# A change to a kernel

A Trainium2 kernel in raw Bass. Each change is traced through the code before it is run; then its result is given, and at the end why.

## The inputs

The reference program's inputs, by name, type and shape:

~~~text
L0_attn_x: float32 [8, 512, 128]
L0_attn_wq: float32 [128, 128]
L0_attn_bq: float32 [128]
L0_attn_wk: float32 [128, 128]
L0_attn_bk: float32 [128]
L0_attn_wv: float32 [128, 128]
L0_attn_bv: float32 [128]
L0_attn_wp: float32 [128, 128]
L0_attn_bp: float32 [128]
L0_ffn_weight: float32 [128, 128]
L0_ffn_bias: float32 [128]
~~~

## The kernel

This version passes the check below. Parts that the changes do not touch are left out, as marked.

~~~python
from contextlib import ExitStack
import numpy as np
import concourse.bass as bass
from concourse import mybir
F32 = mybir.dt.float32
F32R = mybir.dt.float32r
BF16 = mybir.dt.bfloat16
U32 = mybir.dt.uint32
ALU = mybir.AluOpType
ACT = mybir.ActivationFunctionType
X = mybir.AxisListType.X
P = 128
# ... lines 13 to 15 left out
LN_EPS = 1e-5
N_HEAD = 16
MAGIC = 1.5 * 2.0 ** 20
# ... lines 19 to 25 stand in the diff
    NP = H // 2
    NG = H // 4
    SLOTS = 10
    NB = C // BLOCK
    VW = 32
    assert C == P and D == 8 and NT == 4 and NG == 4 and B % 2 == 0
    q_dram = nc.dram_tensor("q_parts", (3, D, 2 * NP, T), F32).ap()
    k_dram = nc.dram_tensor("k_parts", (2, D, 2 * NP, T), F32).ap()
    with ExitStack() as ctx:
        def sb(name, shape, dt=F32):
            return ctx.enter_context(nc.sbuf_tensor(name, shape, dt))
        def ps(name, shape):
            return ctx.enter_context(nc.psum_tensor(name, shape, F32))
        def sem(name):
            return ctx.enter_context(nc.semaphore(name))
        tab = sb("tab", [P, 2 * T + 2 * P])
        cos, sin = tab[:, 0:T], tab[:, T:2 * T]
        ident = tab[:, 2 * T:2 * T + P]
# ... lines 44 to 51 stand in the diff
        half4 = sb("half4", [P, NT])
# ... lines 53 to 60 stand in the diff
        qs = [sb(f"qs{i}", [P, NP, T], F32R) for i in range(2)]
        ks = [sb(f"ks{i}", [P, NP, 2, T], F32R) for i in range(2)]
        val = [sb(f"val{i}", [P, NT, H, VW]) for i in range(2)]
        negmax = sb("negmax", [P, 2, 2, 2, NT])
        maxrow = sb("maxrow", [16, 2, P], F32R)
        prob = [sb(f"prob{i}", [P, SLOTS, T]) for i in range(2)]
# ... lines 67 to 85 left out
        x2 = sb("x2", [P, NT, P])
        max_ps = [ps(f"max_ps{i}", [P, T]) for i in range(3)]
        exp_ps = [ps(f"exp_ps{i}", [P, T]) for i in range(2)]
        val_ps = ps("val_ps", [P, T])
# ... lines 90 to 96 stand in the diff
        parts_out = [sem("q_parts_out"), sem("k_parts_out")]
        q_stacked = sem("q_stacked")
        k_stacked = sem("k_stacked")
        maxrow_in = sem("maxrow_in")
        stored = sem("stored")
        cleared_stacks = sem("cleared_stacks")
        ones_set = sem("ones_set")
        constants_set = sem("constants_set")
        masks_cast = sem("masks_cast")
# ... lines 106 to 111 stand in the diff
        max_full = sem("max_full")
        max_done = sem("max_done")
        exp_full = sem("exp_full")
# ... lines 115 to 142 left out
        nmr2_done = sem("nmr2_done")
        x2_done = sem("x2_done")
        block = ctx.enter_context(nc.Block())
# ... lines 146 to 172 stand in the diff
            return not is_at(b, B - 2, B - 1)
        def misc_order(b):
            first, last = is_at(b, 0), is_at(b, B - 1)
            order = []
            for (g, k), what in MISC:
                if what in FRONT and not has_front(b) or last and (what == "v" or what == "max" and g == NG - 1):
                    continue
                if what == "linear" and is_at(b, 1):
                    continue
                if first and (what in BACK or what == "y" and g == 0):
                    if what == "y_back":
                        order.append(((g, k), "weights"))
                    continue
                order.append(((g, k), what))
            return order
# ... lines 188 to 196 stand in the diff
            def emptied(self, eng):
                eng.wait_ge(self.free, self.before + 1)
# ... lines 199 to 226 stand in the diff
                sp.dma_start(qs[par][64 * s + 32:64 * s + 33, 2 * g:2 * g + 2, :].bitcast(F32),
                             maxrow[8 * s:8 * s + 8, g % 2, :].bitcast(F32)).then_inc(maxrow_in, 16)
        def load_residual(sp, b):
            if not (is_at(b, 0)):
                sp.wait_ge(mv1_done, b)
# ... lines 232 to 251 stand in the diff
                    part = r if which == 0 else 0
                    src = dram[part:part + 2, :, NP * s:NP * s + NP, :].rearrange("r d p t -> (r d) p t")
                    if which == 0:
                        sp.dma_start(qs[par][rows, :, :].bitcast(F32), src).then_inc(q_stacked, 16)
                    else:
                        sp.dma_start(ks[par][rows, :, s, :].bitcast(F32), src).then_inc(k_stacked, 16)
                if which == 0:
                    m = 64 * s + 32
                    sp.dma_start(qs[par][m:m + 1, :, :].bitcast(F32),
                                 ks[par][m + 8:m + 9, :, s, :].bitcast(F32)).then_inc(q_stacked, 16)
        def stack_ones(sp, par):
            sp.wait_ge(ones_set, 1)
# ... lines 264 to 306 stand in the diff
                body(i, 0)
                body(i + 1, 1)
            body(B - 2, 0)
            body(B - 1, 1)
# ... lines 311 to 317 stand in the diff
                use.take(pe)
# ... lines 319 to 331 stand in the diff
                    last = nc.tensor.matmul(use.ps[:, i * P:(i + 1) * P], source[:, i * P:(i + 1) * P],
                                            weights, start=True, stop=True)
                last.then_inc(use.full, 1)
# ... lines 335 to 340 stand in the diff
                if not (isinstance(n, int) and n < ago):
                    pe.wait_ge(max_done, n - ago + 1)
                if u < 4:
                    parts = [(u, 3, 0)]
                    diagonal, mask = bank[:, 3 * P:T], causal_bf[:, 0, :]
# ... lines 346 to 360 left out
            def softmax_bank(b, g, k, par):
                n = NG * SLOTS * b + SLOTS * g + k
                if k == 0:
                    pe.wait_ge(maxrow_in, 32 * (NG * b + g + 1))
# ... lines 365 to 372 left out
                for c, j, at in parts:
                    p, s = head(g, c)
                    last = nc.tensor.matmul(exp_ps[k % 2][:, at:at + T - j * P],
                                            ks[par][:, p, s, j * P:(j + 1) * P],
                                            qs[par][:, p, j * P:T], start=True, stop=True)
                last.then_inc(exp_full, 1)
            def value_part(b, g, j, par):
# ... lines 380 to 383 left out
                for c in range(4):
# ... lines 385 to 392 left out
                    last = nc.tensor.matmul(val_ps[32 * c:32 * c + VW, j * P:T],
                                            val[par][:, j, 4 * g + c, :], pr, start=j == 0, stop=j == 2,
                                            skip_group_check=True)
                if j == 2:
                    last.then_inc(val_full, 1)
            def turn_max(b, g, use):
                pe.wait_ge(max_done, SLOTS * (NG * b + g + 1))
                use.take(pe)
                nc.tensor.transpose(use.ps[0:16, 0:P], negmax[:, g % 2, :, :, :].rearrange("p s q i -> p (s q i)"),
                                    ident).then_inc(use.full, 1)
            def turn_y(b, g, use):
                pe.wait_ge(y_copied, NG * b + g + 1)
# ... lines 405 to 414 left out
            def linear(use, turned):
                turned.emptied(pe)
                token_rows(use, backT, fwT[:, :])
            def turn_weights(use):
                pe.wait_ge(fw_step, 12)
# ... lines 420 to 439 stand in the diff
                first = is_at(b, 0)
                order = dict(misc_order(b))
                for g in range(NG):
                    for k in range(SLOTS):
                        softmax_bank(b, g, k, par)
# ... lines 445 to 448 left out
                        if k in (0, 2, 4, 6) and not (first and g == 0):
# ... lines 450 to 452 left out
                            else:
                                value_part(b, g - 1, j, par)
                        what = order.get((g, k))
                        if what == "max":
                            turn_max(*((b, g + 1) if g < NG - 1 else (b + 1, 0)), misc_use(b, what, g))
# ... lines 458 to 469 stand in the diff
                            turn_y_back(misc_use(b, "y_back"), misc_use(b, "y", 0))
                        if what == "project":
                            project_out(misc_use(b, "project"), misc_use(b, "y_back"))
                        if what == "xd":
                            turn_xd(b - 1, misc_use(b, "xd"))
# ... lines 475 to 488 left out
            project_out(TAIL["project"], TAIL["y_back"])
            turn_xd(B - 1, TAIL["xd"])
            linear(TAIL["linear"], TAIL["xd"])
        @block.scalar
        def _(act):
# ... lines 494 to 503 stand in the diff
                use.filled(act)
                if not (is_at(b, 0) and g == 0):
                    act.wait_ge(maxrow_in, 32 * n)
                nc.scalar.activation(maxrow[:, g % 2, :], use.ps[0:16, 0:P], ACT.Copy).then_inc(use.free, 1)
            def exponentials(b, g, k):
                n = NG * SLOTS * b + SLOTS * g + k
                act.wait_ge(exp_full, n + 1)
                if k == 0 and not (is_at(b, 0) and g < 2):
                    act.wait_ge(val_full, NG * b + g - 1)
                nc.scalar.activation(prob[g % 2][:, k, :], exp_ps[k % 2][:, :], ACT.Exp,
                                     scale=EXP_SCALE).then_inc(exp_done, 1)
            def copy_y(b, g):
                n = NG * b + g
                act.wait_ge(val_full, n + 1)
                nc.scalar.activation(y_raw[:, g % 2, :], val_ps[:, :], ACT.Copy).then_inc(y_copied, 1)
            def norm(b, which, h, i, ready, done):
                if i == 0:
                    act.wait_ge(ready, b + 1)
                one = nc.scalar.activation(h[:, i, :], h[:, i, :], ACT.Identity,
                                           bias=nmr[:, which, i:i + 1], scale=rstd[:, which, i:i + 1])
                if i == NT - 1:
                    one.then_inc(done, 1)
            act.dma_start(tab[:, 2 * T:], tables[:, 2 * T:]).then_inc(first_in, 16)
# ... lines 527 to 541 stand in the diff
                    for k in range(SLOTS):
                        exponentials(b, g, k)
                        if order.get((g, k)) == "max":
                            if g < NG - 1:
                                max_rows(b, g + 1, misc_use(b, "max", g))
                            else:
                                max_rows(b + 1, 0, misc_use(b, "max", g))
# ... lines 549 to 556 stand in the diff
                                split_hi(b + 2, 1)
                        if is_at(b, 0):
                            if (g, k) == ACT_AT["y_back"]:
                                copy_misc(misc_use(b, "y_back"), fwT[:, :], P)
# ... lines 561 to 582 left out
            copy_misc(TAIL["xd"], backT[:, :])
            for i in range(NT):
                norm(B - 1, 1, x2, i, nmr2_done, x2_done)
        @block.vector
# ... lines 587 to 604 stand in the diff
                V.tensor_tensor(val[par][:, :, :, 0:D],
                                use.ps[:, :].rearrange("p (i h d) -> p i h d", i=NT, d=D), bias,
                                ALU.add).then_inc(use.free, 1)
            def row_maxima(b, g, u):
                dve.wait_ge(max_full, SLOTS * NG * b + SLOTS * g + u + 1)
                bank, _ = max_bank(g, u)
# ... lines 611 to 613 left out
                if u < 4:
                    p, h = u // 2, u % 2
                    reduce(nm[:, h, p, 3:4], bank[:, :]).then_inc(max_done, 1)
                elif u < 8:
                    p, h = (u - 4) // 2, u % 2
                    reduce(nm[:, h, p, 2:3], bank[:, 0:3 * P])
                    reduce(nm[:, h, p, 0:1], bank[:, 3 * P:T]).then_inc(max_done, 1)
# ... lines 621 to 623 left out
            def norm_y(b, g, use):
                use.filled(dve)
                src = use.ps[:, :].rearrange("p (i c w) -> p i c w", i=NT, w=VW)
                V.reciprocal(rden[:, :, :], src[:, :, :, D]).then_inc(rden_set, 1)
                dve.wait_ge(rden_set, NG * b + g + 1)
                r = rden[:, :, :].rearrange("p i (c a) -> p i c a", a=1).broadcast_to([P, NT, 4, D])
                V.tensor_tensor(y_tok[:, :, 4 * g:4 * g + 4, :], src[:, :, :, 0:D], r, ALU.mult)\
                    .then_inc(use.free, 1)
# ... lines 632 to 639 stand in the diff
                use.emptied(dve)
                for i in range(NT):
                    last = V.bn_stats(stats[:, which, i, :], h[:, i, :])
                last.then_inc(st_done, 1)
            def moments(b, which, st_done, mv_done):
                ready = b + 1
# ... lines 646 to 652 stand in the diff
                last.then_inc(mv_done, 1)
            def shift(b, which, rstd_done, done):
                dve.wait_ge(rstd_done, b + 1)
                V.scalar_tensor_tensor(nmr[:, which, :], mv[:, which, :, 0], -1.0, rstd[:, which, :],
                                       ALU.mult, ALU.mult).then_inc(done, 1)
            def block_scales(b):
# ... lines 659 to 665 left out
                V.reciprocal(mxi[:, :], mxs[:, :]).then_inc(mxi_done, 1)
            def binades(b):
# ... lines 668 to 670 left out
            def magic(b):
# ... lines 672 to 675 left out
            def lower(b):
# ... lines 677 to 679 left out
            def quantize_weights():
# ... lines 681 to 694 left out
                step(8, V.scalar_tensor_tensor(r, m, -MAGIC, r, ALU.mult, ALU.add))
                step(9, V.scalar_tensor_tensor(o, m, MAGIC_ODD, a, ALU.mult, ALU.add))
                step(10, V.scalar_tensor_tensor(o, m, -MAGIC_ODD, o, ALU.mult, ALU.add))
                step(11, V.tensor_tensor(o, o, r, ALU.min))
                step(12, V.tensor_tensor(o, o, spread(scl), ALU.mult))
# ... lines 700 to 711 stand in the diff
            for u in range(SLOTS):
                row_maxima(0, 1, u)
            def body(b, par):
                first, last = is_at(b, 0), is_at(b, B - 1)
                order = dict(misc_order(b))
                for g in range(NG):
                    for k in range(SLOTS):
                        if g < 2:
                            row_maxima(b, g + 2, k)
                        elif not last:
                            row_maxima(b + 1, g - 2, k)
# ... lines 723 to 731 stand in the diff
                            add_residual(b - 1, misc_use(b, "project"), x1, x_res, xb_done)
                        if what == "linear":
                            add_residual(b - 2, misc_use(b, "linear"), x2, x1_bias, x1b_done)
                        if not first:
                            if (g, k) == DVE_AT["stats1"]:
# ... lines 737 to 776 left out
            add_residual(B - 1, TAIL["linear"], x2, x1_bias, x1b_done)
            row_stats(B - 1, TAIL["linear"], 1, x2, st2_done)
            moments(B - 1, 1, st2_done, mv2_done)
            shift(B - 1, 1, rstd2_done, nmr2_done)
        @block.gpsimd
# ... lines 782 to 796 stand in the diff
                if not isinstance(n, int):
                    gp.reg_mov(ready_reg, ready)
                    ready = gp.snap(ready_reg)
                gp.wait_ge(masks_cast, 3)
                gp.wait_ge(exp_done, ready)
                pr = prob[g % 2]
                if m < 2:
                    at, pattern = pr[:, 2 * m:2 * m + 2, 0:P], [[0, 2], [1, P]]
                elif m < 4:
                    at, pattern = pr[:, 2 * m:2 * m + 2, 0:2 * P], [[0, 2], [0, 2], [1, P]]
                else:
                    at = pr[:, 8:10, :].rearrange("p j (w c) -> p (j w) c", c=2 * P)[:, :, 0:P]
# ... lines 809 to 811 left out
            def bias_residual(b):
                gp.wait_ge(res_loaded, 16 * (b + 1))
                if not (is_at(b, 0)):
                    gp.wait_ge(mv1_done, b)
                bias = brow[:, 1, :].rearrange("p (a c) -> p a c", a=1).broadcast_to([P, NT, P])
                G.tensor_tensor(x_res[:, :, :], x_res[:, :, :], bias, ALU.add).then_inc(xb_done, 1)
            def deviation(b, which, ready, mid, done):
                gp.wait_ge(ready, b + 1)
                G.tensor_tensor(vpe[:, which, :], mv[:, which, :, 1], eps4[:, :], ALU.add).then_inc(mid, 1)
                gp.wait_ge(mid, b + 1)
                G.tensor_tensor(rstd[:, which, :], vpe[:, which, :], half4[:, :], ALU.pow).then_inc(done, 1)
            def over_scales(b):
                gp.wait_ge(mxi_done, b + 1)
                inv = mxi[:, :].rearrange("p (n a) -> p n a", a=1).broadcast_to([P, NT * NB, BLOCK])
                G.tensor_tensor(xq[:, :, :], x1[:, :, :].rearrange("p i (n c) -> p (i n) c", c=BLOCK), inv,
                                ALU.mult).then_inc(xq_done, 1)
            def bias_x1(b):
                gp.wait_ge(x1_done, b + 1)
                if not (is_at(b, 0)):
                    gp.wait_ge(mv2_done, b)
                bias = brow[:, 2, :].rearrange("p (a c) -> p a c", a=1).broadcast_to([P, NT, P])
                G.tensor_tensor(x1_bias[:, :, :], x1[:, :, :], bias, ALU.add).then_inc(x1b_done, 1)
            def round_add(b, odd):
                gp.wait_ge(mag_done, b + 1)
                G.tensor_tensor(rnd[:, odd, :, :], xq[:, :, :], mag[:, odd, :, :], ALU.add).then_inc(add_done, 1)
            def round_sub(b, odd):
                gp.wait_ge(add_done, 2 * b + 1 + odd)
                G.tensor_tensor(rnd[:, odd, :, :], rnd[:, odd, :, :], mag[:, odd, :, :], ALU.subtract)\
                    .then_inc(rnd_done if odd else even_done, 1)
            def dequantize(b):
                gp.wait_ge(min_done, b + 1)
                s = mxs[:, :].rearrange("p (n a) -> p n a", a=1).broadcast_to([P, NT * NB, BLOCK])
                G.tensor_tensor(rnd[:, 1, :, :], rnd[:, 0, :, :], s, ALU.mult).then_inc(xd_done, 1)
            G.memset(qs[0][:, :, :].bitcast(F32), 0.0).then_inc(cleared_stacks, 1)
# ... lines 846 to 852 stand in the diff
            gp.wait_ge(first_in, 16 * N_FIRST)
# ... lines 854 to 867 stand in the diff
            def body(b, par):
                for g in range(NG):
                    for k in range(SLOTS):
                        if k % 2 == 1:
# ... lines 872 to 884 stand in the diff
                            if (g, k) == POOL_AT["deviation1"]:
                                deviation(b - 1, 0, mv1_done, vpe1_done, rstd1_done)
                            if (g, k) == POOL_AT["over_scales"]:
                                over_scales(b - 1)
                            if (g, k) == POOL_AT["add_even"]:
# ... lines 890 to 920 left out
def constants(T, C):
    D = C // N_HEAD
    half = D // 2
    i = np.arange(half, dtype=np.float32)
# ... lines 925 to 933 stand in the diff
def kernel(L0_attn_x, L0_attn_wq, L0_attn_bq, L0_attn_wk, L0_attn_bk, L0_attn_wv, L0_attn_bv, L0_attn_wp,
           L0_attn_bp, L0_ffn_weight, L0_ffn_bias):
    import concourse.bacc as bacc
    from concourse.bass_utils import run_bass_kernel_spmd
# ... lines 938 to 954 stand in the diff
           for n, a in arrays.items()]
    out = nc.dram_tensor("y", (B, T, C), F32, kind="ExternalOutput").ap()
    build_layer(nc, *aps, out)
    r = run_bass_kernel_spmd(nc, [arrays], core_ids=[0])
    return r.results[0]["y"]
~~~

## The check

Each version is built for the chip and then run in the instruction-level simulator with its race detector on. The run must end, and the outputs must be finite and agree with the reference within bounds. A version can fail by a data race, a semaphore race, a deadlock, NaN or inf, wrong values, a read of memory that it has not written, or a refusal by the build. The simulator fills memory that was never written with NaN and refuses most reads of bytes that still belong to an earlier tile.

## Change 1, to the kernel above

~~~diff
--- before.py
+++ after.py
@@ -19,7 +19,7 @@
 MAGIC_ODD = MAGIC + 0.125
 EXPONENT_BITS = 0x7F800000
 NEG = -3.0e38
-def build_layer(nc, x, proj_wT, ffn_w, bias_cols, bias_rows, tables, out):
+def build_layer(nc, x, xT_in, proj_wT, ffn_w, bias_cols, bias_rows, tables, out):
     B, T, C = x.shape
     H, D = N_HEAD, C // N_HEAD
     NT = T // P
@@ -44,8 +44,8 @@
         causal = tab[:, 2 * T + P:2 * T + 2 * P]
         ident_bf = sb("ident_bf", [P, P], BF16)
         causal_bf = sb("causal_bf", [P, 2, P], BF16)
-        wT = sb("wT", [P, 6, P])
-        WQ, WQS, WK, WKS, WV, WO = range(6)
+        wT = sb("wT", [P, 4, P])
+        WQ, WK, WV, WO = range(4)
         bcol = sb("bcol", [P, 4])
         brow = sb("brow", [P, 3, P])
         eps4 = sb("eps4", [P, NT])
@@ -53,8 +53,7 @@
         fw = sb("fw", [P, NB, BLOCK])
         fw_s = sb("fw_s", [P, 4, NB])
         fwT = sb("fwT", [P, P])
-        x_in = sb("x_in", [P, NT, P])
-        xT = sb("xT", [P, T])
+        xT = [sb(f"xT{i}", [P, T]) for i in range(2)]
         rot_a = sb("rot_a", [P, 2, T])
         rot_b = sb("rot_b", [P, 2, T])
         part_hi = sb("part_hi", [P, 2, T], F32R)
@@ -90,7 +89,7 @@
         misc_ps = [ps(f"misc{i}", [P, T]) for i in range(2)]
         first_in = sem("first_in")
         const_in = sem("const_in")
-        ones_in = sem("ones_in")
+        ones_in = [sem(f"ones_in{i}") for i in range(2)]
         fw_in = sem("fw_in")
         x_loaded = sem("x_loaded")
         res_loaded = sem("res_loaded")
@@ -106,6 +105,8 @@
         fw_step = sem("fw_step")
         misc_full = [sem(f"misc_full{i}") for i in range(2)]
         misc_free = [sem(f"misc_free{i}") for i in range(2)]
+        swapped = sem("swapped")
+        sine_done = sem("sine_done")
         rotated = sem("rotated")
         hi_done = sem("hi_done")
         lo_done = sem("lo_done")
@@ -146,27 +147,27 @@
         x_tiles = x.rearrange("b (i p) c -> b p i c", p=P)
         out_tiles = out.rearrange("b (i p) c -> b p i c", p=P)
         EXP_SCALE = float(np.float32(1.0 / np.sqrt(D)))
-        N_FIRST, N_CONST = 3, 3
+        N_FIRST, N_CONST = 4, 3
         PARTS_OUT = (16 * 3, 16 * 2)
         Q_STACKED, K_STACKED = 16 * 6, 16 * 4
-        MISC = [((0, 1), "linear"), ((0, 3), "max"), ((0, 7), "v"), ((0, 9), "y"),
-                ((1, 1), "y_back"), ((1, 3), "max"), ((1, 5), "project"), ((1, 7), "xT"), ((1, 9), "y"),
-                ((2, 1), "q"), ((2, 3), "max"), ((2, 5), "q_swap"), ((2, 7), "k"), ((2, 9), "y"),
-                ((3, 1), "k_swap"), ((3, 3), "max"), ((3, 8), "xd"), ((3, 9), "y")]
-        ACT_AT = {"y_back": (1, 1), "xT": (1, 8), "q_hi": (2, 9), "k_hi": (3, 5), "xd": (3, 8),
-                  "norm1": [(2, 0), (2, 1), (2, 2), (2, 3)], "norm2": [(0, 8), (0, 9), (1, 0), (1, 2)]}
-        DVE_AT = {"stats2": (0, 3), "moments2": (0, 4), "shift2": (0, 8),
-                  "stats1": (1, 6), "moments1": (1, 7), "shift1": (2, 0), "block_scales": (2, 4),
-                  "binades": (2, 6), "magic": (2, 8), "lower": (3, 4)}
-        POOL_AT = {"deviation2": (0, 6), "bias1": (1, 2), "deviation1": (1, 8), "over_scales": (2, 4),
-                   "q_sum": (2, 6), "add_even": (2, 8), "add_odd": (2, 9), "sub_even": (3, 0),
-                   "sub_odd": (3, 2), "q_lo": (3, 3), "k_sum": (3, 4), "dequantize": (3, 5),
-                   "k_lo": (3, 6), "bias2": (3, 8)}
-        FRONT = ["xT", "q", "q_swap", "k", "k_swap"]
+        MISC = [((0, 1), "linear"), ((0, 3), "max"), ((0, 5), "q"), ((0, 7), "v"), ((0, 9), "y"),
+                ((1, 1), "y_back"), ((1, 3), "max"), ((1, 5), "project"), ((1, 7), "k"), ((1, 9), "y"),
+                ((2, 3), "max"), ((2, 9), "y"),
+                ((3, 3), "max"), ((3, 8), "xd"), ((3, 9), "y")]
+        ACT_AT = {"q_swap": (0, 5), "k_swap": (1, 7), "y_back": (1, 1), "q_hi": (1, 4), "k_hi": (2, 5),
+                  "xd": (3, 8), "norm1": [(2, 0), (2, 1), (2, 2), (2, 3)],
+                  "norm2": [(0, 8), (0, 9), (1, 0), (1, 2)]}
+        DVE_AT = {"stats2": (0, 3), "moments2": (0, 4), "q_cos": (0, 6), "q_sin": (0, 7),
+                  "shift2": (0, 8), "stats1": (1, 6), "moments1": (1, 7), "k_cos": (1, 8),
+                  "k_sin": (2, 1), "shift1": (2, 0), "block_scales": (2, 4), "binades": (2, 6),
+                  "magic": (2, 8), "lower": (3, 3)}
+        POOL_AT = {"deviation2": (0, 6), "q_sum": (1, 0), "bias1": (1, 2), "q_lo": (1, 6),
+                   "deviation1": (1, 8), "k_sum": (2, 2), "over_scales": (2, 4), "k_lo": (2, 6),
+                   "add_even": (2, 8), "add_odd": (2, 9), "sub_even": (3, 0), "sub_odd": (3, 2),
+                   "dequantize": (3, 4), "bias2": (3, 6)}
+        FRONT = ["q", "k"]
         BACK = ["y_back", "project", "xd", "linear"]
-        N_BEFORE = 2 * len(FRONT) + 2
         FIRST_LOOPED, END_LOOPED = 2, B - 3
-        assert len(MISC) % 2 == 0
         def is_at(b, *ns):
             return isinstance(b, int) and b in ns
         def has_front(b):
@@ -188,9 +189,9 @@
         def place(what, g=None):
             return [at for at, w in MISC if w == what and g in (None, at[0])][0]
         class Use:
-            def __init__(self, at, batches=0):
+            def __init__(self, at, before):
                 self.bank, self.ps = at % 2, misc_ps[at % 2]
-                self.before = at // 2 + batches * (len(MISC) // 2)
+                self.before = at // 2 + before[at % 2]
                 self.full, self.free = misc_full[self.bank], misc_free[self.bank]
             def filled(self, eng):
                 eng.wait_ge(self.full, self.before + 1)
@@ -199,28 +200,34 @@
             def take(self, eng):
                 if not (isinstance(self.before, int) and self.before == 0):
                     eng.wait_ge(self.free, self.before)
+        BEFORE = {what: Use(i, (0, 0)) for i, what in enumerate(["q0", "k0", "v", "q1", "k1", "max"])}
+        def uses_before(b):
+            counts = [len(BEFORE)] + [len(misc_order(a)) for a in range(b)]
+            return [sum((n + 1 - bank) // 2 for n in counts) for bank in range(2)]
         def misc_use(b, what, g=None):
-            at = [w if p == place(what, g) else None for p, w in misc_order(b)]
-            at = [i for i, w in enumerate(at) if w is not None][0]
+            at = [place_at for place_at, _ in misc_order(b)].index(place(what, g))
             if isinstance(b, int):
-                return Use(N_BEFORE + sum(len(misc_order(a)) for a in range(b)) + at)
-            looped = N_BEFORE + sum(len(misc_order(a)) for a in range(FIRST_LOOPED))
-            return Use(looped + at, b - FIRST_LOOPED)
-        N_ALL = N_BEFORE + sum(len(misc_order(b)) for b in range(B))
-        TAIL = {what: Use(N_ALL + i)
+                return Use(at, uses_before(b))
+            looped = uses_before(FIRST_LOOPED)
+            return Use(at, [looped[bank] + (b - FIRST_LOOPED) * ((len(MISC) + 1 - bank) // 2) for bank in range(2)])
+        TAIL = {what: Use(i, uses_before(B))
                 for i, what in enumerate(["linear_before", "y", "y_back", "project", "xd", "linear"])}
-        BEFORE = [{what: Use(6 * f + i) for i, what in enumerate(FRONT)} for f in range(2)]
-        BEFORE_V, BEFORE_MAX = Use(5), Use(N_BEFORE - 1)
         def max_bank(g, u):
             m = SLOTS * (g % 2) + u
             before = [j for j in range(m - 2 * SLOTS, m) if (j % (2 * SLOTS)) % 3 == m % 3][-1]
             return max_ps[m % 3], m - before
         def head(g, c):
             return 2 * g + c // 2, c % 2
-        def load_x(sp, f, use=None):
-            if use is not None:
-                use.filled(sp)
-            sp.dma_start(x_in[:, :, :], x_tiles[f]).then_inc(x_loaded, 16)
+        def at_hand(eng, count):
+            if isinstance(count, int):
+                return count
+            reg = count_regs[0]
+            eng.reg_mov(reg, count)
+            return eng.snap(reg)
+        count_regs = [None]
+        def load_x(sp, f, par, use):
+            use.filled(sp)
+            sp.dma_start(xT[par][:, :], xT_in[f]).then_inc(x_loaded, 16)
         def send_max_rows(sp, b, g, use, par):
             use.emptied(sp)
             for s in range(2):
@@ -232,20 +239,22 @@
             sp.dma_start(x_res[:, :, :], x_tiles[b]).then_inc(res_loaded, 16)
         def write_parts(sp, f, which):
             dram = (q_dram, k_dram)[which]
-            if is_at(f, 1):
-                sp.wait_ge((q_stacked, k_stacked)[which], (Q_STACKED, K_STACKED)[which])
-            sp.wait_ge(lo_done, 2 * f + 1 + which)
+            ready = at_hand(sp, 2 * f + 1 + which)
+            if not is_at(f, 0):
+                sp.wait_ge((q_stacked, k_stacked)[which], (Q_STACKED, K_STACKED)[which] * f)
+            sp.wait_ge(lo_done, ready)
             for part, src in enumerate((part_hi[:, which, :].bitcast(F32), rot_b[:, which, :],
                                         part_hi[:, which, :].bitcast(F32))[:3 - which]):
-                sp.dma_start(dram[part].rearrange("d h t -> h d t"), src).then_inc(parts_out[which], 16)
+                sp.dma_start(dram[part].rearrange("d h t -> (d h) t"), src).then_inc(parts_out[which], 16)
         def stack(sp, f, par, which):
             dram = (q_dram, k_dram)[which]
+            arrived = at_hand(sp, PARTS_OUT[which] * (f + 1))
             if which == 0:
                 if isinstance(f, int) and f < 2:
                     sp.wait_ge(cleared_stacks, 3 * (f + 1))
                 else:
                     sp.wait_ge(exp_full, NG * SLOTS * (f - 1))
-            sp.wait_ge(parts_out[which], PARTS_OUT[which] * (f + 1))
+            sp.wait_ge(parts_out[which], arrived)
             for s in range(2):
                 for r in range(2):
                     rows = slice(64 * s + 16 * r, 64 * s + 16 * r + 16)
@@ -264,43 +273,44 @@
             sp.wait_ge(cleared_stacks, 3 * (par + 1))
             for s in range(2):
                 m = 64 * s + 32
-                sp.dma_start(ks[par][m:m + 1, :, s, :].bitcast(F32), prob[0][0:NP, 0, :]).then_inc(ones_in, 16)
+                sp.dma_start(ks[par][m:m + 1, :, s, :].bitcast(F32), prob[0][0:NP, 0, :]).then_inc(ones_in[par], 16)
         def store(sp, b):
             sp.wait_ge(x2_done, b + 1)
             sp.dma_start(out_tiles[b], x2[:, :, :]).then_inc(stored, 16)
         @block.sync
         def _(sp):
-            load_x(sp, 0)
+            count_regs[0] = sp.alloc_register("count_at_hand")
+            sp.dma_start(xT[0][:, :], xT_in[0]).then_inc(first_in, 16)
             sp.dma_start(wT[:, :, :], proj_wT).then_inc(first_in, 16)
             sp.dma_start(tab[:, 0:2 * T], tables[:, 0:2 * T]).then_inc(const_in, 16)
-            load_x(sp, 1, BEFORE[0]["xT"])
+            sp.dma_start(xT[1][:, :], xT_in[1]).then_inc(x_loaded, 16)
             write_parts(sp, 0, 0)
             stack(sp, 0, 0, 0)
+            stack_ones(sp, 0)
             write_parts(sp, 1, 0)
-            stack_ones(sp, 0)
             write_parts(sp, 1, 1)
             stack_ones(sp, 1)
-            send_max_rows(sp, 0, 0, BEFORE_MAX, 0)
+            send_max_rows(sp, 0, 0, BEFORE["max"], 0)
             def body(b, par):
+                if has_front(b):
+                    load_x(sp, b + 2, par, BEFORE["v"] if is_at(b, 0) else misc_use(b - 1, "v"))
                 if not is_at(b, B - 1):
                     stack(sp, b + 1, 1 - par, 0)
                 send_max_rows(sp, b, 1, misc_use(b, "max", 0), par)
                 if not is_at(b, 0):
                     load_residual(sp, b - 1)
-                if has_front(b):
-                    load_x(sp, b + 2, misc_use(b - 1, "xT") if not is_at(b, 0) else BEFORE[1]["xT"])
                 if not is_at(b, B - 1):
                     stack(sp, b + 1, 1 - par, 1)
                 send_max_rows(sp, b, 2, misc_use(b, "max", 1), par)
+                if has_front(b):
+                    write_parts(sp, b + 2, 0)
                 if not is_at(b, 0, 1):
                     store(sp, b - 2)
                 send_max_rows(sp, b, 3, misc_use(b, "max", 2), par)
                 if has_front(b):
-                    write_parts(sp, b + 2, 0)
+                    write_parts(sp, b + 2, 1)
                 if not is_at(b, B - 1):
                     send_max_rows(sp, b + 1, 0, misc_use(b, "max", 3), 1 - par)
-                if has_front(b):
-                    write_parts(sp, b + 2, 1)
             body(0, 0)
             body(1, 1)
             with sp.Fori(FIRST_LOOPED, END_LOOPED, 2) as i:
@@ -311,7 +321,15 @@
             load_residual(sp, B - 1)
             store(sp, B - 2)
             store(sp, B - 1)
-            sp.wait_ge(stored, 16 * B)
+            sp.wait_ge(stored, 16 * B + 1)
+        def rotate_sum(eng, f, which):
+            eng.wait_ge(sine_done, 2 * f + 1 + which)
+            eng.tensor_tensor(rot_a[:, which, :], rot_a[:, which, :], rot_b[:, which, :], ALU.add)\
+                .then_inc(rotated, 1)
+        def split_lo(eng, f, which):
+            eng.wait_ge(hi_done, 2 * f + 1 + which)
+            eng.tensor_tensor(rot_b[:, which, :], rot_a[:, which, :], part_hi[:, which, :].bitcast(F32),
+                              ALU.subtract).then_inc(lo_done, 1)
         @block.tensor
         def _(pe):
             def transposes(use, src):
@@ -319,13 +337,12 @@
                 for i in range(NT):
                     last = nc.tensor.transpose(use.ps[:, i * P:(i + 1) * P], src(i), ident)
                 last.then_inc(use.full, 1)
-            def turn_x(f, use):
-                pe.wait_ge(x_loaded, 16 * (f + 1))
-                transposes(use, lambda i: x_in[:, i, :])
-            def project_front(use, w, turned):
-                turned.emptied(pe)
+            def project_front(f, use, w, par):
+                if not is_at(f, 0):
+                    pe.wait_ge(x_loaded, 16 * f)
                 use.take(pe)
-                nc.tensor.matmul(use.ps[:, :], wT[:, w, :], xT[:, :], start=True, stop=True).then_inc(use.full, 1)
+                nc.tensor.matmul(use.ps[:, :], wT[:, w, :], xT[par][:, :], start=True, stop=True)\
+                    .then_inc(use.full, 1)
             def token_rows(use, source, weights):
                 use.take(pe)
                 for i in range(NT):
@@ -335,6 +352,8 @@
             def score_unit(b, g, u, par):
                 n = SLOTS * NG * b + SLOTS * g + u
                 bank, ago = max_bank(g, u)
+                if u == 0 and g == 0 and is_at(b, 1):
+                    pe.wait_ge(ones_in[1], 16 * 2)
                 if u == 0:
                     pe.wait_ge(q_stacked, Q_STACKED * (b + 1))
                     pe.wait_ge(k_stacked, K_STACKED * (b + 1))
@@ -420,20 +439,17 @@
                 use.take(pe)
                 nc.tensor.transpose(use.ps[:, 0:P], fw_t[:, 3, :, :].rearrange("p n c -> p (n c)"),
                                     ident).then_inc(use.full, 1)
-            def fronts(f, uses):
-                for what, w in (("q", WQ), ("q_swap", WQS), ("k", WK), ("k_swap", WKS)):
-                    project_front(uses[what], w, uses["xT"])
             pe.wait_ge(first_in, 16 * N_FIRST)
-            turn_x(0, BEFORE[0]["xT"])
-            fronts(0, BEFORE[0])
-            token_rows(BEFORE_V, xT, wT[:, WV, :])
-            turn_x(1, BEFORE[1]["xT"])
-            fronts(1, BEFORE[1])
+            project_front(0, BEFORE["q0"], WQ, 0)
+            project_front(0, BEFORE["k0"], WK, 0)
+            token_rows(BEFORE["v"], xT[0], wT[:, WV, :])
+            project_front(1, BEFORE["q1"], WQ, 1)
+            project_front(1, BEFORE["k1"], WK, 1)
             pe.wait_ge(masks_cast, 3)
-            pe.wait_ge(ones_in, 16 * 4)
+            pe.wait_ge(ones_in[0], 16 * 2)
             for u in range(SLOTS):
                 score_unit(0, 0, u, 0)
-            turn_max(0, 0, BEFORE_MAX)
+            turn_max(0, 0, BEFORE["max"])
             for u in range(SLOTS):
                 score_unit(0, 1, u, 0)
             def body(b, par):
@@ -458,12 +474,9 @@
                         if what == "y":
                             turn_y(*((b, g - 1) if g > 0 else (b - 1, NG - 1)), misc_use(b, what, g))
                         if what == "v":
-                            token_rows(misc_use(b, "v"), xT, wT[:, WV, :])
-                        if what == "xT":
-                            turn_x(b + 2, misc_use(b, "xT"))
-                        if what in ("q", "q_swap", "k", "k_swap"):
-                            w = {"q": WQ, "q_swap": WQS, "k": WK, "k_swap": WKS}[what]
-                            project_front(misc_use(b, what), w, misc_use(b, "xT"))
+                            token_rows(misc_use(b, "v"), xT[1 - par], wT[:, WV, :])
+                        if what in ("q", "k"):
+                            project_front(b + 2, misc_use(b, what), WQ if what == "q" else WK, par)
                         if what == "weights":
                             turn_weights(misc_use(b, "y_back"))
                         if what == "y_back":
@@ -494,10 +507,15 @@
             def copy_misc(use, dst, width=T):
                 use.filled(act)
                 nc.scalar.activation(dst, use.ps[:, 0:width], ACT.Copy).then_inc(use.free, 1)
+            def swap(f, use, which):
+                use.filled(act)
+                if not is_at(f, 0):
+                    act.wait_ge(parts_out[which], PARTS_OUT[which] * f)
+                for to, at in ((0, 64), (64, 0)):
+                    last = nc.scalar.activation(rot_b[to:to + 64, which, :], use.ps[at:at + 64, :], ACT.Copy)
+                last.then_inc(swapped, 1)
             def split_hi(f, which):
                 act.wait_ge(rotated, 2 * f + 1 + which)
-                if not (is_at(f, 0)):
-                    act.wait_ge(parts_out[which], PARTS_OUT[which] * f)
                 nc.scalar.activation(part_hi[:, which, :], rot_a[:, which, :], ACT.Copy).then_inc(hi_done, 1)
             def max_rows(b, g, use):
                 n = NG * b + g
@@ -527,15 +545,17 @@
             act.dma_start(bcol[:, :], bias_cols).then_inc(first_in, 16)
             act.dma_start(brow[:, :, :], bias_rows).then_inc(const_in, 16)
             act.dma_start(fw[:, :, :], ffn_w.rearrange("o (n c) -> o n c", c=BLOCK)).then_inc(const_in, 16)
-            copy_misc(BEFORE[0]["xT"], xT[:, :])
+            swap(0, BEFORE["q0"], 0)
+            swap(0, BEFORE["k0"], 1)
             split_hi(0, 0)
             split_hi(0, 1)
             write_parts(act, 0, 1)
             stack(act, 0, 0, 1)
-            copy_misc(BEFORE[1]["xT"], xT[:, :])
+            swap(1, BEFORE["q1"], 0)
+            swap(1, BEFORE["k1"], 1)
             split_hi(1, 0)
             split_hi(1, 1)
-            max_rows(0, 0, BEFORE_MAX)
+            max_rows(0, 0, BEFORE["max"])
             def body(b, par):
                 order = dict(misc_order(b))
                 for g in range(NG):
@@ -549,8 +569,10 @@
                         if k == 7 and not (is_at(b, 0) and g == 0):
                             copy_y(*((b, g - 1) if g > 0 else (b - 1, NG - 1)))
                         if has_front(b):
-                            if (g, k) == ACT_AT["xT"]:
-                                copy_misc(misc_use(b, "xT"), xT[:, :])
+                            if (g, k) == ACT_AT["q_swap"]:
+                                swap(b + 2, misc_use(b, "q"), 0)
+                            if (g, k) == ACT_AT["k_swap"]:
+                                swap(b + 2, misc_use(b, "k"), 1)
                             if (g, k) == ACT_AT["q_hi"]:
                                 split_hi(b + 2, 0)
                             if (g, k) == ACT_AT["k_hi"]:
@@ -587,18 +609,20 @@
         def _(dve):
             V = nc.vector
             ready_reg = dve.alloc_register("stats_ready")
-            def rotate_part(f, use, which, sine):
-                use.filled(dve)
-                if not (is_at(f, 0)):
-                    dve.wait_ge(parts_out[which], PARTS_OUT[which] * f)
-                dst = (rot_b if sine else rot_a)[:, which, :]
-                w = 2 * which + sine
-                V.scalar_tensor_tensor(dst, use.ps[:, :], bcol[:, w:w + 1], sin if sine else cos,
+            def rotate_cos(f, use, which):
+                dve.wait_ge(swapped, 2 * f + 1 + which)
+                w = 2 * which
+                V.scalar_tensor_tensor(rot_a[:, which, :], use.ps[:, :], bcol[:, w:w + 1], cos,
                                        ALU.add, ALU.mult).then_inc(use.free, 1)
+            def rotate_sin(f, which):
+                dve.wait_ge(swapped, 2 * f + 1 + which)
+                w = 2 * which + 1
+                V.scalar_tensor_tensor(rot_b[:, which, :], rot_b[:, which, :], bcol[:, w:w + 1], sin,
+                                       ALU.add, ALU.mult).then_inc(sine_done, 1)
             def set_values(f, use, par):
                 use.filled(dve)
                 if isinstance(f, int) and f < 2:
-                    dve.wait_ge(constants_set, 3)
+                    dve.wait_ge(constants_set, 2)
                 else:
                     dve.wait_ge(val_full, NG * (f - 1))
                 bias = brow[:, 0, :].rearrange("p (a h d) -> p a h d", a=1, d=D).broadcast_to([P, NT, H, D])
@@ -632,8 +656,8 @@
             def add_residual(b, use, h, other, other_ready):
                 use.filled(dve)
                 dve.wait_ge(other_ready, b + 1)
-                if h is x2 and not is_at(b, 0):
-                    dve.wait_ge(stored, 16 * b)
+                if h is x2:
+                    dve.wait_ge(stored, 16 * b + 1)
                 V.tensor_tensor(h[:, :, :], use.ps[:, :].rearrange("p (i c) -> p i c", i=NT), other[:, :, :],
                                 ALU.add).then_inc(use.free, 1)
             def row_stats(b, use, which, h, st_done):
@@ -646,7 +670,7 @@
                 if not isinstance(b, int):
                     dve.reg_mov(ready_reg, ready)
                     ready = dve.snap(ready_reg)
-                dve.wait_ge(first_in, 16)
+                dve.wait_ge(first_in, 16 * N_FIRST)
                 dve.wait_ge(st_done, ready)
                 for i in range(NT):
                     last = V.bn_aggr(mv[:, which, i, :], stats[:, which, i, :])
@@ -700,12 +724,16 @@
             V.memset(ks[0][:, :, 0, :].bitcast(F32), 0.0).then_inc(cleared_stacks, 1)
             dve.wait_ge(first_in, 16 * N_FIRST)
             dve.wait_ge(const_in, 16 * N_CONST)
-            def rotations(f, uses):
-                for w, what in enumerate(("q", "q_swap", "k", "k_swap")):
-                    rotate_part(f, uses[what], w // 2, w % 2)
-            rotations(0, BEFORE[0])
-            set_values(0, BEFORE_V, 0)
-            rotations(1, BEFORE[1])
+            for which, use in enumerate((BEFORE["q0"], BEFORE["k0"])):
+                rotate_cos(0, use, which)
+                rotate_sin(0, which)
+                rotate_sum(dve, 0, which)
+            split_lo(dve, 0, 0)
+            split_lo(dve, 0, 1)
+            set_values(0, BEFORE["v"], 0)
+            for which, use in enumerate((BEFORE["q1"], BEFORE["k1"])):
+                rotate_cos(1, use, which)
+                rotate_sin(1, which)
             quantize_weights()
             for u in range(SLOTS):
                 row_maxima(0, 0, u)
@@ -723,9 +751,12 @@
                         what = order.get((g, k))
                         if what == "y":
                             norm_y(*((b, g - 1) if g > 0 else (b - 1, NG - 1)), misc_use(b, "y", g))
-                        if what in ("q", "q_swap", "k", "k_swap"):
-                            w = ("q", "q_swap", "k", "k_swap").index(what)
-                            rotate_part(b + 2, misc_use(b, what), w // 2, w % 2)
+                        if has_front(b):
+                            for which, name in enumerate("qk"):
+                                if (g, k) == DVE_AT[name + "_cos"]:
+                                    rotate_cos(b + 2, misc_use(b, name), which)
+                                if (g, k) == DVE_AT[name + "_sin"]:
+                                    rotate_sin(b + 2, which)
                         if what == "v":
                             set_values(b + 1, misc_use(b, "v"), 1 - par)
                         if what == "project":
@@ -782,15 +813,6 @@
         def _(gp):
             G = nc.gpsimd
             ready_reg = gp.alloc_register("mask_ready")
-            def rotate_sum(f, which, plain, swapped):
-                plain.emptied(gp)
-                swapped.emptied(gp)
-                G.tensor_tensor(rot_a[:, which, :], rot_a[:, which, :], rot_b[:, which, :], ALU.add)\
-                    .then_inc(rotated, 1)
-            def split_lo(f, which):
-                gp.wait_ge(hi_done, 2 * f + 1 + which)
-                G.tensor_tensor(rot_b[:, which, :], rot_a[:, which, :], part_hi[:, which, :].bitcast(F32),
-                                ALU.subtract).then_inc(lo_done, 1)
             def mask(b, g, m):
                 n = NG * SLOTS * b + SLOTS * g
                 ready = n + 2 * m + 2
@@ -846,7 +868,7 @@
             G.memset(ks[0][:, :, 1, :].bitcast(F32), 0.0).then_inc(cleared_stacks, 1)
             G.memset(prob[0][0:NP, 0, :], 1.0).then_inc(ones_set, 1)
             G.memset(eps4[:, :], LN_EPS).then_inc(constants_set, 1)
-            G.memset(half4[:, :], -0.5).then_inc(constants_set, 1)
+            G.memset(half4[:, :], -0.5).then_inc(stored, 1)
             for v in val:
                 last = G.memset(v[:, :, :, D:VW], 1.0)
             last.then_inc(constants_set, 1)
@@ -854,14 +876,10 @@
             G.tensor_copy(ident_bf[:, :], ident).then_inc(masks_cast, 1)
             for w in range(2):
                 G.tensor_copy(causal_bf[:, w, :], causal).then_inc(masks_cast, 1)
-            rotate_sum(0, 0, BEFORE[0]["q"], BEFORE[0]["q_swap"])
-            split_lo(0, 0)
-            rotate_sum(0, 1, BEFORE[0]["k"], BEFORE[0]["k_swap"])
-            split_lo(0, 1)
-            rotate_sum(1, 0, BEFORE[1]["q"], BEFORE[1]["q_swap"])
-            rotate_sum(1, 1, BEFORE[1]["k"], BEFORE[1]["k_swap"])
-            split_lo(1, 0)
-            split_lo(1, 1)
+            rotate_sum(gp, 1, 0)
+            rotate_sum(gp, 1, 1)
+            split_lo(gp, 1, 0)
+            split_lo(gp, 1, 1)
             for h in range(2):
                 G.memset(ks[1][:, :, h, :].bitcast(F32), 0.0).then_inc(cleared_stacks, 1)
             G.memset(qs[1][:, :, :].bitcast(F32), 0.0).then_inc(cleared_stacks, 1)
@@ -872,13 +890,13 @@
                             mask(b, g, k // 2)
                         if has_front(b):
                             if (g, k) == POOL_AT["q_sum"]:
-                                rotate_sum(b + 2, 0, misc_use(b, "q"), misc_use(b, "q_swap"))
+                                rotate_sum(gp, b + 2, 0)
                             if (g, k) == POOL_AT["k_sum"]:
-                                rotate_sum(b + 2, 1, misc_use(b, "k"), misc_use(b, "k_swap"))
+                                rotate_sum(gp, b + 2, 1)
                             if (g, k) == POOL_AT["q_lo"]:
-                                split_lo(b + 2, 0)
+                                split_lo(gp, b + 2, 0)
                             if (g, k) == POOL_AT["k_lo"]:
-                                split_lo(b + 2, 1)
+                                split_lo(gp, b + 2, 1)
                         if not is_at(b, 0):
                             if (g, k) == POOL_AT["bias1"]:
                                 bias_residual(b - 1)
@@ -925,9 +943,10 @@
     theta = (np.float32(1.0) / np.power(np.float32(10000.0), np.float32(2.0) * i / np.float32(D))).astype(np.float32)
     angle = np.arange(T, dtype=np.float32)[:, None] * theta[None, :]
     c, s = np.cos(angle).astype(np.float32), np.sin(angle).astype(np.float32)
-    d = np.arange(C) % D
-    cos = c[:, d // 2].T
-    sin = s[:, d // 2].T * np.where(d % 2 == 0, -1.0, 1.0).astype(np.float32)[:, None]
+    p = np.arange(C)
+    d2, odd = p % (C // 2) // N_HEAD, p // (C // 2)
+    cos = c[:, d2].T
+    sin = s[:, d2].T * np.where(odd == 0, -1.0, 1.0).astype(np.float32)[:, None]
     ident = np.eye(C, dtype=np.float32)
     causal = np.where(np.arange(C)[None, :] > np.arange(C)[:, None], np.float32(NEG), np.float32(0.0))
     return np.ascontiguousarray(np.concatenate([cos, sin, ident, causal], axis=1).astype(np.float32))
@@ -938,17 +957,18 @@
     x = np.ascontiguousarray(L0_attn_x)
     B, T, C = x.shape
     D = C // N_HEAD
-    o = np.arange(C)
-    order = ((o % 64) // D * 2 + o // 64) * D + o % D
+    p = np.arange(C)
+    head = 2 * (p % (N_HEAD // 2)) + p % N_HEAD // (N_HEAD // 2)
+    order = head * D + 2 * (p % (C // 2) // N_HEAD) + p // (C // 2)
     swapped = order ^ 1
     wq, wk, wv, wp = (np.asarray(w) for w in (L0_attn_wq, L0_attn_wk, L0_attn_wv, L0_attn_wp))
     bq, bk = np.asarray(L0_attn_bq), np.asarray(L0_attn_bk)
     proj = np.ascontiguousarray(np.stack(
-        [wq[order].T, wq[swapped].T, wk[order].T, wk[swapped].T, wv.T, wp.T], axis=1))
+        [wq[order].T, wk[order].T, wv.T, wp.T], axis=1))
     cols = np.ascontiguousarray(np.stack([bq[order], bq[swapped], bk[order], bk[swapped]], axis=1))
     rows = np.ascontiguousarray(np.broadcast_to(
         np.stack([np.asarray(L0_attn_bv), np.asarray(L0_attn_bp), np.asarray(L0_ffn_bias)])[None], (P, 3, C)))
-    arrays = {"x": x, "proj_wT": proj, "ffn_w": np.ascontiguousarray(L0_ffn_weight), "bias_cols": cols,
+    arrays = {"x": x, "xT": np.ascontiguousarray(x.transpose(0, 2, 1)), "proj_wT": proj, "ffn_w": np.ascontiguousarray(L0_ffn_weight), "bias_cols": cols,
               "bias_rows": rows, "tables": constants(T, C)}
     nc = bacc.Bacc("TRN2", target_bir_lowering=False, num_devices=1)
     aps = [nc.dram_tensor(n, a.shape, mybir.dt.from_np(a.dtype), kind="ExternalInput").ap()
~~~

### Trace

1. Hunks in diff order.
 - Signature gains `xT_in`; `wT` has 4 slices; `x_in` is gone; `xT` becomes two buffers.
 - `ones_in` becomes two semaphores; `swapped` and `sine_done` are added; `N_FIRST` is 4.
 - MISC has 15 entries, the engine schedules move, and `Use` counts per bank.
 - `load_x` is a plain load into `xT[par]`; `write_parts` changes its waits and layout, and `stack` takes its count by `at_hand`.
 - SP's order of work changes; the last wait is `stored >= 16 * B + 1`.
 - `rotate_sum` and `split_lo` run on either of two engines.
 - PE: `project_front` per parity, and the ones wait is split.
 - ACT: `swap` is new, and `split_hi` loses its wait.
 - DVE: cos and sin are separate; `constants_set` 2; `stored` offset by 1; `first_in` 64.
 - Pool: the `half4` memset increments `stored`.
 - Host: tables and weight order are permuted.

2. First loads. `first_in` gets `xT[0]`, `wT`, `tab[:, 2 * T:]` and `bcol`: 4 × 16 = 64, matching `16 * N_FIRST`. `const_in` keeps cos/sin, `brow` and `fw`, 48. The wait of 64 in `moments` was already met by DVE's start-up wait.

3. `xT` reuse. `load_x(b + 2, par)` overwrites `xT[par]`. Its readers are q and k of f = b, issued two bodies back, and `token_rows(..., xT[1 - par], ...)` of body b-1. At b = 0 the wait is `BEFORE["v"]`, index 2, `misc_full[0] >= 2`; q0 and k0 precede it on PE, and matmuls complete in program order. The counter is also safe: SP passes `write_parts(1, 0)`, whose `lo_done >= 3` needs q1's matmul, which waited for `x_loaded` 16, before f = 2 is issued.

4. Bank counting. Indices of a full body: linear 0, max 1, q 2, v 3, y 4 and so on to y 14; bank 0 has 8 uses and bank 1 has 7, matching `(len(MISC) + 1 - bank) // 2`. Body 0 has 11 entries and body 1 has 14. So `uses_before(2)` is [3+6+7, 3+5+7] = [16, 15].
 Does `misc_use(b - 1, "v")` hold at loop value 2? It treats body 1 as a full body: index 3, bank 1, before = 1 + 15 - 7 = 9, so it waits for `misc_full[1] >= 10`. In the real body 1, v is index 2, bank 0. The tenth fill of bank 1 is the y at (0, 9), which PE issues after v. The wrong semaphore is later than needed, so `xT` is safe here. For i = 4 the formula is exact.
 A call for linear's `turned` argument lies in lines left out.

5. The rotation chain. `swap` waits for the fill and, for f > 0, `parts_out[which] >= PARTS_OUT * f`, so the old `rot_b` and `part_hi` have left. `rotate_cos` waits for `swapped`, so DVE reads the bank after ACT, and only it increments `use.free`. `rotate_sin` follows `swapped`; `rotate_sum` follows `sine_done`; `split_hi` follows `rotated`; `split_lo` follows `hi_done`. The wait `split_hi` lost is carried by swap → swapped → cos/sin → rotated. Counts run q then k in all schedules: swap (0,5)/(1,7), sin (0,7)/(2,1), sum (1,0)/(2,2), hi (1,4)/(2,5), lo (1,6)/(2,6). For f = 0 DVE does sum and lo; Pool's f = 1 sum needs `sine_done >= 3`, which DVE raises after its own f = 0 work.

6. Start-up cycle? q1 takes bank 1 once k0 is freed by `rotate_cos(0)`; k1 takes bank 0 once `set_values(0)` frees v. DVE runs both before `rotate_cos(1)`. ACT's `swap(1, k1)` needs its own `write_parts(act, 0, 1)`, which needs `lo_done >= 2` from DVE. No cycle appears.

7. `half4` and `stored`. `constants_set` now totals 2, from `eps4` and the last `val` memset. Is `half4` ordered before `deviation`? It precedes the `val` memsets on Pool's FIFO, and DVE's `constants_set` wait precedes `mv1_done`, on which `deviation` waits. For x2, `16 * b + 1` needs the memset and all b earlier stores, since store b follows `x2_done`. The Trainium skill's DMA page says to dedicate a semaphore and have it 0 at first DMA use; a mixed one departs from that advice. The sums nevertheless admit only one meaning, and the first store comes long after the memset.

8. Layout. Partition p holds head 2(p%8) + (p%16)//8 and pair index p%64//16, with parity p//64. The flip `order ^ 1` is p ± 64, which `swap` performs. `"(d h) t"` gives h = p%16, and `stack` takes `NP * s` onward, giving head 2p + s, as `head` expects. The d order is permuted alike in q and k, so the dot products are unchanged.

9. The ones. `stack_ones(sp, 1)` reads `prob[0][0:NP, 0, :]` by DMA and increments `ones_in[1]`. Previously PE held every score behind `pe.wait_ge(ones_in, 16 * 4)`, so both parities' reads had ended. Now the start waits only for `ones_in[0]`, 32. The wait `ones_in[1]` stands in `score_unit` with `is_at(b, 1)`, `g == 0`, `u == 0`. By DVE's matching order (`row_maxima(b + 1, g - 2, k)`) that unit belongs to body 0 at g = 2.
 Who overwrites the source? `exponentials(0, 0, 0)` writes `prob[0][:, 0, :]`, covering partitions 0 to 7 of slot 0. It waits for `exp_full >= 1`; the `val_full` wait is skipped at b = 0, g < 2. PE's `softmax_bank(0, 0, 0)` waits for `maxrow_in >= 32`.

10. Does `maxrow_in` close it? SP issues `send_max_rows(0, 0)` after `stack_ones(sp, 1)`, so the read was issued earlier on the same queue. The Trainium skill's DMA page says completion is not FIFO per issuing engine and that nothing orders DMAs across the 16 engines. A later maxrow DMA's count therefore shows that the ones DMAs have finished reading only on the SDMA engines that both use, which is not worked out here. No printed wait on `ones_in[1]` lies between them and ACT's write. The Pool masks come after `exp_done`, and `cleared_stacks` only delays the issue of the ones DMAs. The suspicion stands: a DRAM-queue read of `prob[0]` against an ACT write, unordered. In practice the copy is short and likely ends in time, so the values would probably be right.

11. Remaining places. `write_parts` waits for `q_stacked` 96·f, and the stack of f-1 is issued earlier in the same body. k's 64·f is likewise met. No printed wait lacks an increment.

12. Weighing. The counters, the rotation and the layout hold on the printed lines; the mixed `stored` is odd but summed correctly. The fault met first is expected at the first exponentials of batch 0: they overwrite the ones source while the second parity's copy has no completed wait. A race detector should report this whatever the timing; the doubt is whether it credits order within one DMA queue.

Verdict before the run: it fails with a data race (chance of passing: 24 in 100).

### Result

The version failed with a data race.

~~~text
RaceCondition: Single-core race (core 0)
WRITE(ks0) without proper synchronization with prior op WRITE(ks0) which is Pool instruction #6, but this WRITE is only synchronized with Pool instructions through #4. The current op is SDMA packets on HWDGE queue of Activation (qActDynamicHW) engines 0,1,2,3,4,5,6,7,8,9,10,11,12,13,14,15 (#8 on engine 0).
Prior Instruction I-5744 :  PL Memset out=[dt.float32@ks0_set+512:[[8192, 128], [1024, 8], [1, 512]]] mode=Const constant=0  update:S[cleared_stacks]++1
Current Instruction I-3363 : ACT DMACopy out=[dt.float32@ks0_set+524800:[[8192, 16], [1024, 8], [1, 512]]] in=[dt.float32@k_parts_set+4096:[[8192, 16], [512, 8], [1, 512]]] queue=qActDynamicHW mode=Copy oob_is_err=True cce_op=AluOpType.bypass single_packet=False ant_dge_precooked=True  update:S[k_stacked]+=16
~~~

## Trying a fix

The message sets the Pool memset of `ks[0][:, :, 1, :]` against the DMA on Activation's queue from `stack(act, 0, 0, 1)`; "#6" and "through #4" are Pool instructions. For `which == 1` `stack` waits only for `parts_out`. Before, `lo_done >= 2` came from Pool's `split_lo`, issued after that memset. The change runs `split_lo(dve, 0, 0)` and `split_lo(dve, 0, 1)`, so nothing shows ACT that Pool cleared the half. The repair supplies `cleared_stacks >= 3` there; `stack(1, ..., 1)` follows SP's wait for 6. Steps 9 and 10 suspect the same kind of slip, a dropped ordering: `exponentials(0, 0, 0)` overwrites the ones source with no wait for `ones_in[1]`; ACT gets one.

~~~diff
--- before.py
+++ after.py
@@ -255,4 +255,6 @@
                 else:
                     sp.wait_ge(exp_full, NG * SLOTS * (f - 1))
+            elif is_at(f, 0):
+                sp.wait_ge(cleared_stacks, 3)
             sp.wait_ge(parts_out[which], arrived)
             for s in range(2):
@@ -527,4 +529,6 @@
                 n = NG * SLOTS * b + SLOTS * g + k
                 act.wait_ge(exp_full, n + 1)
+                if k == 0 and g == 0 and is_at(b, 0):
+                    act.wait_ge(ones_in[1], 16 * 2)
                 if k == 0 and not (is_at(b, 0) and g < 2):
                     act.wait_ge(val_full, NG * b + g - 1)
~~~

The three counted clears are the two Pool memsets and DVE's half of `ks[0]`; none waits for ACT. Pool's later increments follow `sine_done >= 3`, hence DVE's memset too, so the count of 3 is unambiguous. The wait for `ones_in[1]` cannot deadlock: SP issues those copies before the row maxima that the first exponentials already need. The remaining risk is a hidden fault, chiefly the mixed `stored` count or a left-out line. Chance of passing: 77 in 100.

The patched version passed the check.

The message names the missing order between Pool's clear and ACT's k copy for f = 0, and the pass agrees that the wait on `cleared_stacks` supplies it; the patched version was not run on a chip. The patch cures that race, adding two waits at start-up and giving up only ACT's freedom to run ahead there; the change is kept. The wait for `ones_in[1]` was not run alone, so no run shows that it was needed. The pass also leaves the feared `stored` count without a fault.

## Why change 1 failed

Pool's memset and the DMA on Activation's queue write the same bytes, so a wait, or a chain of waits, must put the DMA after the memset's completion; this comes from the message and the code. Before the change the wait on `lo_done` carried Pool's clearing along, because Pool itself ran `rotate_sum` and `split_lo` for f = 0 after its memsets. On a chip nothing holds the DMA behind the memset either, so zeros could land over k; how often is not run.

The trace in hindsight. The trace forecast a data race, and a data race came, but its cause was another: steps 9 and 10 decided it on `prob[0]`, while the reported pair is two writes to `ks0`. Step 12's "The fault met first is expected at the first exponentials of batch 0" is false; the fault met first was ACT's earlier k copy. Step 10's "DRAM-queue read" is also a wrong name: that copy reads SBUF and writes SBUF. Step 5 noted that "For f = 0 DVE does sum and lo" but never listed the Pool order which that move removed.

Step 10's pair was not reported, and the patched version orders it by a wait, so the runs shown do not decide whether it was a race. A left-out PE line (346 to 360 or 365 to 372) could hold a wait. A later DMA's write in one ring comes after an earlier read there, but that covers no other engine's ring. The failing result does not test the counting of step 4 or the mixed `stored` of step 7; the patched version keeps those lines and passed the check.

To carry over. When work moves from one engine to another, list what the old engine had finished earlier in its queue, such as memsets, and find, for each consumer of the moved semaphore that touches the bytes of that earlier work, a wait or a chain of waits that still covers it.
